# A change to a kernel

A Trainium2 kernel in raw Bass. Each change is traced through the code before it is run; then its result is given, and at the end why.

## The inputs

The reference program's inputs, by name, type and shape:

~~~text
x: float32 [100000, 64]
src: int32 [50000]
dst: int32 [50000]
edge_attr_64: float32 [50000, 64]
L0_gnn_eps: float32 [1]
L1_gnn_W1: float32 [3, 64, 128]
L1_gnn_b1: float32 [3, 128]
L1_gnn_gamma: float32 [3, 128]
L1_gnn_beta: float32 [3, 128]
L1_gnn_W2: float32 [3, 128, 64]
L1_gnn_b2: float32 [3, 64]
L1_gnn_eps: float32 [3]
L2_gnn_WQ: float32 [64, 64]
L2_gnn_bQ: float32 [64]
L2_gnn_WK: float32 [64, 64]
L2_gnn_bK: float32 [64]
L2_gnn_WE: float32 [64, 64]
L2_gnn_bE: float32 [64]
L2_gnn_WV: float32 [64, 64]
L2_gnn_bV: float32 [64]
L3_gnn_W: float32 [64, 128]
L3_gnn_gamma: float32 [64]
L3_gnn_beta: float32 [64]
L3_gnn_running_mean: float32 [64]
L3_gnn_running_var: float32 [64]
~~~

## The kernel

This version passes the check below. Parts that the changes do not touch are left out, as marked.

~~~python
import concourse.bass as bass
from concourse import mybir
from contextlib import ExitStack, contextmanager
FP32 = mybir.dt.float32
INT32 = mybir.dt.int32
BF16 = mybir.dt.bfloat16
FP16 = mybir.dt.float16
ALU = mybir.AluOpType
ACT = mybir.ActivationFunctionType
AX = mybir.AxisListType
P = 128
N_NODES, N_EDGES, D, HID, HEADS = 100000, 50000, 64, 128, 8
CH = 16
CHUNK = P * CH
STEPS = 25
# ... lines 16 to 22 left out
QT = 4
ESTEPS = -(-TILES // (2 * QT))
COLS = 400
# ... lines 26 to 30 left out
WT = 4
NODE_SPLIT = N_EDGES // 400
GROUP = 8
RING_GROUPS = 10
# ... lines 35 to 38 left out
class Stage:
# ... lines 40 to 44 left out
    def sem(self, name):
        self.sems.append(self.nc.alloc_semaphore(name=f"{self.name}_{name}"))
        return self.sems[-1]
    def pair(self, name):
        return [self.sem(f"{name}0"), self.sem(f"{name}1")]
    def sb(self, name, shape, dt=FP32):
        return self.ctx.enter_context(self.nc.sbuf_tensor(f"{self.name}_{name}", shape, dt))
    def ps(self, name, shape):
        return self.ctx.enter_context(self.nc.psum_tensor(f"{self.name}_{name}", shape, FP32))
    def block(self):
        return self.nc.Block()
# ... lines 56 to 60 left out
def wait(eng, sem, value):
    if not (isinstance(value, int) and value <= 0):
        eng.wait_ge(sem, value)
def loop(eng, steps, step, peel_last=False):
    step(0)
    with eng.Fori(1, steps - peel_last) as i:
        step(i)
    if peel_last:
        step(steps - 1)
def chunk(table, c):
    return table[bass.ds(c * CHUNK, CHUNK), :].rearrange("(p j) f -> p j f", p=P)
def flat_chunk(table, c):
    return table[bass.ds(c * CHUNK, CHUNK), :].rearrange("(p j) f -> p (j f)", p=P)
def setup(nc, st, I, C, src_rows, dst_rows):
    stage, loaded, built, turned = (st.sem(x) for x in ("stg_filled", "params_loaded", "consts_built", "turned"))
    rows_loaded, rows_stored, cols_ready = st.sem("rows_loaded"), st.sem("rows_stored"), st.sem("cols_ready")
    var_ready, std_ready, dve_done = st.sem("var_ready"), st.sem("std_ready"), st.sem("dve_done")
    NB = COLS // 4
    rows = [st.sb(f"idx_rows{k}", [NB, 4, P], INT32) for k in range(2)]
# ... lines 80 to 110 left out
    with st.block() as block:
        @block.gpsimd
        def _(pool):
# ... lines 114 to 118 left out
            nc.gpsimd.memset(C["lower"][:, :], 1.0).then_inc(stage, 1)
# ... lines 120 to 129 left out
        def _(sp):
            sp.wait_ge(stage, 9)
            for k, name in enumerate(("src", "dst")):
                whole = I[name][0:full * P].rearrange("(t e) -> t e", e=P)
                sp.dma_start(rows[k][:, 0:3, :], whole[0:3 * NB, :].rearrange("(b t) e -> t b e", b=3)).then_inc(rows_loaded, 16)
                sp.dma_start(rows[k][0:full - 3 * NB, 3, :], whole[3 * NB:full, :]).then_inc(rows_loaded, 16)
                sp.dma_start(rows[k][full - 3 * NB:full - 3 * NB + 1, 3, 0:tail], row1(I[name][full * P:N_EDGES])).then_inc(rows_loaded, 16)
            for to, of in loads:
                sp.dma_start(to, of).then_inc(loaded, 16)
            sp.wait_ge(rows_loaded, 96)
            for k, table in enumerate((src_rows, dst_rows)):
                sp.dma_start(table.rearrange("(b t) e -> t b e", b=4), rows[k][:, :, :]).then_inc(rows_stored, 16)
            sp.wait_ge(rows_stored, 32)
            sp.wait_ge(loaded, 16 * NL)
        @block.tensor
        def _(pe):
            pe.wait_ge(built, 2)
            for k in range(2):
                pe.wait_ge(cols_ready, k + 1)
                for b in range(4):
                    last = nc.tensor.transpose(cols_ps[k][:, b * NB:(b + 1) * NB], rows_f[k][:, b, :], C["iden"][0:NB, 0:NB])
                last.then_inc(turned, 1)
            pe.wait_ge(loaded, 16 * NL)
            nc.tensor.transpose(w3_ps[:, 0:D], w3[:, :], C["iden"][0:D, 0:D]).then_inc(turned, 1)
        @block.vector
        def _(dve):
            dve.wait_ge(rows_loaded, 96)
            for k in range(2):
                nc.vector.tensor_copy(rows_f[k][:, :, :], rows[k][:, :, :]).then_inc(cols_ready, 1)
            for k, name in enumerate(("src", "dst")):
                dve.wait_ge(turned, k + 1)
                nc.vector.tensor_copy(C[name + "_f"][:, :], cols_ps[k][:, 0:COLS])
                nc.vector.tensor_copy(C[name + "_i"][:, :], cols_ps[k][:, 0:COLS])
            dve.wait_ge(stage, 9)
            nc.vector.tensor_copy(C["spare"][:, :], C["spare_i"][:, :])
# ... lines 165 to 168 left out
            nc.vector.tensor_scalar(var, var, BN_EPS, None, ALU.add).then_inc(var_ready, 1)
# ... lines 170 to 174 left out
        def _(act):
            act.wait_ge(var_ready, 1)
            nc.scalar.activation(C["ec"][:, 3 * D:4 * D], C["ec"][:, 3 * D:4 * D], ACT.Sqrt).then_inc(std_ready, 1)
def plan(nc, st, I, C, dst_rows):
    loaded, loaded2, laid, tail, summed, packed = (st.sem(x) for x in ("loaded", "loaded2", "laid", "tail", "summed", "packed"))
    rel_done = st.sem("rel_done")
    NB, W = COLS // 4, WINDOWS
    rows = st.sb("rows", [NB, 4, P], INT32)
# ... lines 183 to 194 left out
    with st.block() as block:
        @block.sync
        def _(sp):
            sp.dma_start(rows[:, :, :], dst_rows.rearrange("(b t) e -> t b e", b=4)).then_inc(loaded, 16)
            sp.dma_start(a[:, :], I["dst"].rearrange("(p j) -> p j", j=COLS)).then_inc(loaded, 16)
            sp.dma_start(b[:, :], I["dst"].rearrange("(p j) -> p j", j=COLS)).then_inc(loaded, 16)
            sp.wait_ge(loaded, 48)
            n = NODE_SPLIT - 1
            sp.dma_start(b[0:n, :], I["dst"][1:1 + n * COLS].rearrange("(p j) -> p j", j=COLS)).then_inc(loaded2, 16)
            sp.dma_start(b[n:n + 1, 0:COLS - 1], I["dst"][1 + n * COLS:N_EDGES].rearrange("(p j) -> p j", p=1)).then_inc(loaded2, 16)
            sp.wait_ge(loaded2, 32)
        @block.gpsimd
        def _(pool):
            nc.gpsimd.iota(thr_i[:, :], pattern=[[WIN, W + 1]], base=0, channel_multiplier=0).then_inc(laid, 1)
            nc.gpsimd.iota(lo_i[:, :], pattern=[[GROUP, CHUNKS], [0, WPC]], base=-GROUP, channel_multiplier=0).then_inc(laid, 1)
            nc.gpsimd.iota(hi_i[:, :], pattern=[[GROUP, CHUNKS], [0, WPC]], base=2 * GROUP - WT, channel_multiplier=0).then_inc(laid, 1)
            nc.gpsimd.iota(C["place_i"][:, :], pattern=[[1, NPP], [NPP, P]], base=0, channel_multiplier=0).then_inc(laid, 1)
        @block.tensor
        def _(pe):
            pe.wait_ge(tail, 12)
            for k in range(8):
                ps = full if k < 4 else begun
                last = nc.tensor.matmul(ps[:, 0:W + 1], C["ones_sq"][0:NB, :], below[k][:, :], start=k % 4 == 0, stop=k % 4 == 3)
            last.then_inc(summed, 1)
            pe.wait_ge(packed, 1)
            nc.tensor.matmul(verdict[:, 0:4], C["ones_sq"][:, :], bad[:, :], start=True, stop=True).then_inc(summed, 1)
        @block.vector
        def _(dve):
# ... lines 223 to 230 left out
            dve.wait_ge(loaded, 48)
# ... lines 232 to 264 left out
            def window_targets(w):
                _, firsts = nc.values_load_multi_w_load_instructions(t0_i[0:1, bass.ds(w, 4)], engines=[mybir.EngineType.DVE], min_val=0, max_val=COLS - WT,
# ... lines 267 to 274 left out
            nc.vector.tensor_tensor(rel, rel, thr_i[:, 0:W].unsqueeze(2).to_broadcast([P, W, WT]), ALU.subtract).then_inc(rel_done, 1)
def window_sum(nc, st, C, base_table, h_table=None, messages=None):
# ... lines 277 to 282 left out
    admitted = st.sem("admitted")
# ... lines 284 to 296 left out
    def ring_part(i, s, part):
        tiles = bass.ds(((2 * i + s) % RING_GROUPS) * GROUP, GROUP)
# ... lines 299 to 304 left out
    with st.block() as block:
        @block.sync
        def _(sp):
            def load(i, s):
                wait(sp, t_stored[s], 16 * i)
                sp.dma_start(base[s][:, :, :], windows(base_table, 2 * i + s)).then_inc(base_loaded[s], 16)
            def step(i, last):
                for s in range(2):
                    wait(sp, t_ready[s], i + 1)
                    sp.dma_start(windows(base_table, 2 * i + s), base[s][:, :, :]).then_inc(t_stored[s], 16)
                    if not last:
                        load(i + 1, s)
            load(0, 0)
            load(0, 1)
            pairs(sp, step)
            for s in range(2):
                sp.wait_ge(t_stored[s], 16 * STEPS)
        @block.gpsimd
        def _(pool):
            def step(i, last):
                for s in range(2):
                    if messages is not None:
                        wait(pool, r_done[s], i)
                        group = messages[bass.ds((2 * i + s) * (GROUP // QT), GROUP // QT), :, :].rearrange("q p f -> p q f")
                        pool.dma_start(raw[s][:, :, :].rearrange("p (q t) f -> p q (t f)", t=QT), group).then_inc(gathered[s], 16)
                        continue
                    wait(pool, idx_ready[s], i + 1)
                    wait(pool, r_done[s], i)
                    nc.gpsimd.sem_inc(admitted, 1)
                    for k in range(GROUP):
                        pool.indirect_dma_start(out=raw[s][:, k, :], out_offset=None, in_=h_table,
                                                in_offset=bass.IndirectOffsetOnAxis(ap=gi[s][:, k:k + 1], axis=0)).then_inc(gathered[s], 16)
            pairs(pool, step)
        @block.scalar
        def _(act):
            def columns(i, s):
                wait(act, gathered[s], GATHERED * i)
                nc.scalar.copy(gi[s][:, :], C["src_i"][:, bass.ds((2 * i + s) * GROUP, GROUP)]).then_inc(idx_ready[s], 1)
            def windows_of(i, s):
                wait(act, hot_ready[1], 2 * i + s - 1)
                nc.scalar.copy(rel[s][:, :], C["rel"][:, bass.ds((2 * i + s) * WPC * WT, WPC * WT)]).then_inc(rel_ready[s], 1)
            def split(i, s):
                wait(act, gathered[s], GATHERED * (i + 1))
                wait(act, hot_used[1], 2 * i + s - 2)
                nc.scalar.copy(ring_part(i, s, 0), raw[s][:, :, :]).then_inc(hi_done[s], 1)
                wait(act, r_done[s], i + 1)
                nc.scalar.copy(ring_part(i, s, 1), rest[s][:, :, :]).then_inc(mid_done[s], 1)
            def step(i, last):
                for s in range(2):
                    if not last and messages is None:
                        columns(i + 1, s)
                    if not (last and s):
                        split(*G1(i, s))
                        windows_of(*G1(i, s))
# ... lines 359 to 365 left out
        def _(dve):
# ... lines 367 to 380 left out
            def combine(i, s):
# ... lines 382 to 384 left out
                nc.vector.tensor_tensor(total, total, agg[s][:, :, 0:D], ALU.add).then_inc(half_added[s], 1)
                wait(dve, half_added[s], i + 1)
                nc.vector.tensor_tensor(total, total, agg[s][:, :, D:2 * D], ALU.add).then_inc(t_ready[s], 1)
            def step(i, last):
                for s in range(2):
                    if not (last and s):
                        remainder(*G1(i, s))
                    one_hot(i, s, 0)
                    if not (last and s):
                        low(*G1(i, s))
                    one_hot(i, s, 1)
                    if s or not (isinstance(i, int) and i == 0):
                        combine(i - 1 + s, 1 - s)
# ... lines 398 to 400 left out
            combine(STEPS - 1, 1)
        @block.tensor
        def _(pe):
            def step(i, last):
                for s in range(2):
# ... lines 406 to 408 left out
                    for r in range(2):
                        wait(pe, hot_ready[r], 2 * i + s + 1)
                        for j in range(HW):
                            w = (2 * i + s) * WPC + r * HW + j
                            _, at = nc.values_load_multi_w_load_instructions(
                                C["ring_off"][0:1, bass.ds(w * WT, WT)], engines=[mybir.EngineType.PE], min_val=0, max_val=RT - 1,
                                skip_runtime_bounds_check_because="the plan takes them modulo the ring")
                            for k in range(NPP):
                                to = agg[s][:, (r * HW + j) * NPP + k, :]
                                for t in range(WT):
                                    ones = hot[r][:, j * WT + t, k * P:(k + 1) * P]
                                    nc.tensor.matmul(to, ones, ring_hm[:, bass.ds(at[t], 1), :], start=t == 0, stop=False)
# ... lines 421 to 464 stand in the diff
                             "std_ready", "rstd_ready", "h_ready", "base_ready", "h_stored", "base_stored"))
    kept = st.pair("kept")
    x = [st.sb(f"x{s}", [P, CH, D]) for s in range(2)]
    xc = [st.sb(f"xc{s}", [P, CH, D]) for s in range(2)]
    sq = [st.sb(f"sq{s}", [P, CH, D]) for s in range(2)]
    h = [st.sb(f"h{s}", [P, CH, D]) for s in range(2)]
# ... lines 471 to 473 left out
    wide = lambda t: t[:, :].unsqueeze(2).to_broadcast([P, CH, D])
    with st.block() as block:
        @block.sync
        def _(sp):
            def step(i):
                for s in range(2):
                    wait(sp, used[s], i)
                    if add_source:
                        wait(sp, kept[s], i)
                    c = 2 * i + s
                    if padded or not isinstance(i, int) or c < NODE_CHUNKS:
                        sp.dma_start(x[s][:, :, :], chunk(source, c)).then_inc(loaded[s], 16)
                    elif c == NODE_CHUNKS:
                        rows = source[c * CHUNK:N_NODES, :].rearrange("(p j) f -> p j f", j=CH)
                        sp.dma_start(x[s][0:NODE_PARTS, :, :], rows).then_inc(loaded[s], 16)
                    else:
                        sp.dma_start(x[s][:, :, :], chunk(source, s)).then_inc(loaded[s], 16)
            loop(sp, STEPS, step, peel_last=True)
        @block.vector
        def _(dve):
            def step(i):
                for s in range(2):
                    wait(dve, loaded[s], 16 * i + 16)
                    wait(dve, h_ready[s], i)
                    nc.vector.tensor_reduce(s1[s][:, :], x[s][:, :, :], AX.X, ALU.add).then_inc(summed[s], 1)
                    wait(dve, summed[s], i + 1)
                    nc.vector.tensor_scalar(mean[s][:, :], s1[s][:, :], 1.0 / D, None, ALU.mult).then_inc(mean_ready[s], 1)
# ... lines 501 to 504 left out
                    nc.vector.sem_inc(used[s], 1)
                for s in range(2):
                    wait(dve, squared[s], i + 1)
                    nc.vector.tensor_reduce(s2[s][:, :], sq[s][:, :, :], AX.X, ALU.add).then_inc(ssum[s], 1)
                    wait(dve, ssum[s], i + 1)
                    nc.vector.tensor_scalar(var[s][:, :], s2[s][:, :], 1.0 / D, LN_EPS, ALU.mult, ALU.add).then_inc(var_ready[s], 1)
                for s in range(2):
# ... lines 512 to 515 left out
                    nc.vector.scalar_tensor_tensor(h[s][:, :, :], xc[s][:, :, :], 0.0, wide(rstd[s]), ALU.max, ALU.mult).then_inc(h_ready[s], 1)
                    if add_source:
                        wait(dve, h_ready[s], i + 1)
                        wait(dve, kept[s], i + 1)
                        nc.vector.scalar_tensor_tensor(base[s][:, :, :], h[s][:, :, :], eps_col, base[s][:, :, :], ALU.mult, ALU.add).then_inc(base_ready[s], 1)
            loop(dve, STEPS, step)
        @block.scalar
        def _(act):
            def step(i):
# ... lines 525 to 527 left out
                for s in range(2) if add_source else ():
                    wait(act, base_stored[s], 16 * i)
                    nc.scalar.copy(base[s][:, :, :], x[s][:, :, :]).then_inc(kept[s], 1)
# ... lines 531 to 533 left out
                for s in range(2):
                    wait(act, h_ready[s], i + 1)
                    act.dma_start(chunk(h_table, 2 * i + s), h[s][:, :, :]).then_inc(h_stored[s], 16)
# ... lines 537 to 543 left out
            for s in range(2):
                act.wait_ge(h_stored[s], 16 * STEPS)
                if base_table is not None:
                    act.wait_ge(base_stored[s], 16 * STEPS)
def batch_stats(nc, st, C, table, l):
    loaded, used = st.pair("t_loaded"), st.pair("t_used")
    added, summed, tail = st.pair("added"), st.sem("summed"), st.sem("tail")
    zeroed, mm, std_ready = st.sem("zeroed"), st.sem("mm"), st.sem("std_ready")
# ... lines 552 to 556 left out
    cols = st.sb("cols", [P, 8])
# ... lines 558 to 561 left out
    with st.block() as block:
        @block.sync
        def _(sp):
            def step(i):
                for s in range(2):
                    wait(sp, used[s], i)
                    wait(sp, added[s], i)
                    sp.dma_start(t[s][:, :], flat_chunk(table, 2 * i + s)).then_inc(loaded[s], 16)
            loop(sp, STEPS, step)
        @block.tensor
        def _(pe):
            nc.tensor.matmul(gram[:, 0:P], C["zeros"][:, :], C["zeros"][:, :], start=True, stop=False)
            def step(i):
                for s in range(2):
                    wait(pe, loaded[s], 16 * i + 16)
                    c = 2 * i + s
                    n = P if not isinstance(i, int) or c < NODE_CHUNKS else NODE_PARTS if c == NODE_CHUNKS else 0
                    for q in range(CH // 2) if n else ():
                        two = t[s][0:n, q * PAIR:(q + 1) * PAIR]
                        last = nc.tensor.matmul(gram[:, 0:P], two, two, start=False, stop=False)
                    if n:
                        last.then_inc(used[s], 1)
# ... lines 584 to 596 left out
        def _(dve):
# ... lines 598 to 605 left out
            def step(i):
                for s in range(2):
                    c = 2 * i + s
                    n = P if not isinstance(i, int) or c < NODE_CHUNKS else NODE_PARTS if c == NODE_CHUNKS else 0
                    if n:
                        wait(dve, loaded[s], 16 * i + 16)
                        wait(dve, added[s], i)
                        nc.vector.tensor_tensor(acc[s][0:n, :], acc[s][0:n, :], t[s][0:n, :], ALU.add).then_inc(added[s], 1)
# ... lines 614 to 637 left out
        def _(act):
            act.wait_ge(tail, 8)
            nc.scalar.activation(cols[:, 2:3], cols[:, 2:3], ACT.Sqrt).then_inc(std_ready, 1)
def mlp(nc, st, C, table, l, h_table=None, base_table=None, eps_col=None, residual=None, out=None):
    final = out is not None
    loaded, t_used = st.pair("t_loaded"), st.pair("t_used")
    x_loaded, x_used = st.pair("x_loaded"), st.pair("x_used")
    y_stored, b_stored, y_ready, b_ready = st.pair("y_stored"), st.pair("b_stored"), st.pair("y_ready"), st.pair("b_ready")
    units = lambda n: [[st.sem(f"{n}{s}{r}") for r in range(2)] for s in range(2)]
    turned, tt_ready, hid_ps_ready, hid_ready, y_ps_ready, y_done = (
        units(n) for n in ("turned", "tt_ready", "hid_ps_ready", "hid_ready", "y_ps_ready", "y_done"))
    high_ready, rest_ready, middle_ready, low_ready, w2_split = (*(units(n) for n in ("high_ready", "rest_ready", "middle_ready", "low_ready")), st.sem("w2_split"))
# ... lines 650 to 661 left out
    w1, w2, b2 = C["w1"][l], C["w2"][l], C["b2"][l]
    PAIR, HALF = 2 * D, CHW // 2
    UNITS = [(s, r) for s in range(2) for r in range(2)]
    with st.block() as block:
        @block.sync
        def _(sp):
            def step(i):
# ... lines 669 to 677 stand in the diff
            def turn(i, s, r):
                wait(pe, loaded[s], 16 * i + 16)
                wait(pe, tt_ready[1 - s][r], i + s)
                for q in range(4):
                    lo = r * HALF + q * PAIR
                    last = nc.tensor.transpose(t_ps[r][:, q * P:(q + 1) * P], t[s][:, lo:lo + PAIR], C["iden"][:, :])
                last.then_inc(turned[s][r], 1)
# ... lines 685 to 700 left out
            def step(i, first, last):
                for k, (s, r) in enumerate(UNITS):
                    if k < 3:
                        turn(i, *UNITS[k + 1])
                    elif not last:
                        turn(i + 1, *UNITS[0])
                    hidden(i, s, r)
                    if k > 1:
                        output(i, *UNITS[k - 2])
                    elif not first:
                        output(i - 1, *UNITS[k + 2])
# ... lines 712 to 720 left out
        def _(act):
            def relu(i, s, r):
                wait(act, hid_ps_ready[s][r], i + 1)
                wait(act, low_ready[1 - s][r], i + s)
                for e in range(2):
                    last = nc.scalar.activation(hid[r][:, e, :], hid_ps[r][e][:, :], ACT.Relu, bias=C["bn_shift"][:, 0:1], scale=C["bn_scale"][:, 0:1])
                last.then_inc(hid_ready[s][r], 1)
            def split(i, s, r):
                wait(act, hid_ready[s][r], i + 1)
                wait(act, y_ps_ready[1 - s][r], i + s)
                nc.scalar.copy(hid_part[r][0][:, :, :], hid[r][:, :, :]).then_inc(high_ready[s][r], 1)
                wait(act, rest_ready[s][r], i + 1)
                nc.scalar.copy(hid_part[r][1][:, :, :], hid[r][:, :, :]).then_inc(middle_ready[s][r], 1)
            def step(i):
                for s, r in UNITS:
                    relu(i, s, r)
                    split(i, s, r)
            loop(act, STEPS, step)
        @block.vector
        def _(dve):
# ... lines 741 to 751 left out
            def finish(i, s, r):
                wait(dve, y_ps_ready[s][r], i + 1)
                half = slice(r * HALF, (r + 1) * HALF)
                if final:
                    wait(dve, x_loaded[s], 16 * i + 16)
                elif r == 0:
                    wait(dve, b_stored[s], 16 * i)
                if r == 0:
                    wait(dve, y_stored[s], 16 * i)
                yh = y[s][:, half]
                nc.vector.tensor_tensor(yh.rearrange("p (k f) -> p k f", f=D), y_ps[r][:, :].rearrange("p (k f) -> p k f", f=D),
                                        b2[:, :].unsqueeze(1).to_broadcast([P, 8, D]), ALU.add).then_inc(y_done[s][r], 1)
                if final:
                    wait(dve, y_done[s][r], i + 1)
                    nc.vector.tensor_tensor(b[s][:, half], yh, b[s][:, half], ALU.add).then_inc(b_ready[s], 1)
                else:
                    wait(dve, y_done[s][r], i + 1)
                    nc.vector.tensor_scalar(b[s][:, half], yh, eps_col, None, ALU.mult).then_inc(b_ready[s], 1)
            def step(i, first, last):
                for k, (s, r) in enumerate(UNITS):
                    if k < 3:
                        evict(i, *UNITS[k + 1])
                    elif not last:
                        evict(i + 1, *UNITS[0])
                    split(i, s, r)
                    if k > 1:
                        finish(i, *UNITS[k - 2])
                    elif not first:
                        finish(i - 1, *UNITS[k + 2])
# ... lines 781 to 789 left out
            evict(0, *UNITS[0])
            step(0, True, False)
            with dve.Fori(1, STEPS - 1) as i:
                step(i, False, False)
            step(STEPS - 1, False, True)
            finish(STEPS - 1, *UNITS[2])
# ... lines 796 to 810 stand in the diff
                    pool.wait_ge(b_stored[s], 16 * STEPS)
def edges(nc, st, C, kind, h_table, base_table, rows_dram, gather_cols, target, edge_attr=None, messages=None):
    scatters = messages is None
    K = len(gather_cols)
    WIDE = K * D
    gathered = [st.pair(f"gathered_{name}") for name in gather_cols]
    admitted = st.sem("admitted")
    scattered, g_idx, s_idx = st.pair("scattered"), st.pair("gather_idx"), st.pair("scatter_idx")
    rows_loaded, eq_ready, merged_ps, merged_ready = (st.pair(x) for x in ("rows_loaded", "eq_ready", "merged_ps", "merged_ready"))
    msg_stored, zeros_stored = st.pair("msg_stored"), st.sem("zeros_stored")
    if scatters:
# ... lines 822 to 827 stand in the diff
    gi = [[st.sb(f"gi{s}{g}", [P, QT], INT32) for g in range(K)] for s in range(2)]
    tiles = lambda c: bass.ds(c * QT, QT)
    if K == 2:
        turned, gt_ready, prod_ps, read, act_in, act_out, msg_ready, worked = (
            st.pair(x) for x in ("turned", "gt_ready", "prod_ps", "prod_read", "act_in", "act_out", "msg_ready", "worked"))
        GT = [st.sb(f"GT{s}", [P, QT * P]) for s in range(2)]
# ... lines 834 to 838 left out
    if kind == "attention":
        scored = st.pair("scored")
        ea_loaded, et_ready = st.pair("ea_loaded"), st.pair("et_ready")
# ... lines 842 to 849 left out
    if kind == "conv":
        diff_ready = st.pair("diff_ready")
# ... lines 852 to 854 left out
    with st.block() as block:
        @block.sync
        def _(sp):
            def attributes(i, s):
                wait(sp, turned[s], i)
                first = (2 * i + s) * QT
                if not isinstance(i, int):
                    sp.dma_start(ea[s][:, :, :], edge_attr[bass.ds(first * P, QT * P), :].rearrange("(t p) f -> p t f", p=P)).then_inc(ea_loaded[s], 16 * QT)
# ... lines 863 to 868 left out
            def load(i, s):
                if scatters:
                    wait(sp, eq_ready[s], i)
                    sp.dma_start(rows[s][:, :, :], rows_dram[tiles(2 * i + s), :].rearrange("(a t) e -> a t e", a=1).partition_broadcast(P)).then_inc(rows_loaded[s], 16)
                if kind == "attention":
                    attributes(i, s)
            def store(i, s):
                wait(sp, msg_ready[s], i + 1)
                sp.dma_start(messages[bass.ds(2 * i + s, 1), :, :].rearrange("a p f -> p (a f)"), msg[s][:, :, :].rearrange("p t f -> p (t f)")).then_inc(msg_stored[s], 16)
            def step(i):
                for s in range(2):
                    load(i, s)
                    if not scatters and (s or not (isinstance(i, int) and i == 0)):
                        store(i - 1 + s, 1 - s)
# ... lines 883 to 893 left out
        def _(pool):
            def gather(i, s, k):
# ... lines 896 to 899 left out
                for g in range(K):
                    pool.indirect_dma_start(out=G[s][:, k, g * D:(g + 1) * D], out_offset=None, in_=h_table,
                                            in_offset=bass.IndirectOffsetOnAxis(ap=gi[s][g][:, k:k + 1], axis=0)).then_inc(gathered[g][s], 16)
            def scatter(i, s, k):
                if k == 0:
                    wait(pool, s_idx[s], i + 1)
                    wait(pool, merged_ready[s], i + 1)
                    wait(pool, scattered[1 - s], 16 * QT * (i + s))
                else:
                    wait(pool, scattered[s], 16 * (QT * i + k))
                nc.gpsimd.sem_inc(admitted, 1)
                pool.indirect_dma_start(out=base_table, out_offset=bass.IndirectOffsetOnAxis(ap=si[s][:, k:k + 1], axis=0),
                                        in_=merged[s][:, k, :], in_offset=None, compute_op=ALU.add).then_inc(scattered[s], 16)
            for k in range(QT):
                gather(0, 0, k)
            def step(i):
                for s in range(2):
                    if not scatters:
                        for k in range(QT):
                            gather(i + s, 1 - s, k)
                        continue
                    for k in range(QT):
                        gather(i + s, 1 - s, k)
                        if s or not (isinstance(i, int) and i == 0):
                            scatter(i - 1 + s, 1 - s, k)
            loop(pool, ESTEPS, step)
            for k in range(QT) if scatters else ():
                scatter(ESTEPS - 1, 1, k)
            for s in range(2) if scatters else ():
                pool.wait_ge(scattered[s], 16 * QT * ESTEPS)
            for g in range(K):
                pool.wait_ge(gathered[g][0], 16 * QT * (ESTEPS + 1))
        @block.scalar
        def _(act):
            def gather_columns(i, s):
                wait(act, g_free[s], i)
# ... lines 936 to 944 stand in the diff
                nc.scalar.copy(GT[s][:, :], gt_ps[:, :]).then_inc(gt_ready[s], 1)
                if kind == "attention":
                    nc.scalar.copy(ET[s][:, :], et_ps[:, 0:2 * P]).then_inc(et_ready[s], 1)
            gather_columns(0, 0)
            if K == 2:
                gather_columns(0, 1)
            def step(i):
                for s in range(2):
                    if K == 1:
                        gather_columns(i + s, 1 - s)
# ... lines 955 to 963 stand in the diff
                    if kind == "conv":
                        nc.scalar.activation(sg[s][:, :, :], z[s][:, :, :], ACT.Sigmoid).then_inc(act_out[s], 1)
            loop(act, ESTEPS, step)
        @block.tensor
        def _(pe):
            def merge(i, s):
                wait(pe, eq_ready[s], i + 1)
                wait(pe, merged_ready[s], i)
                if K == 2:
# ... lines 973 to 975 left out
                for k in range(QT):
                    last = nc.tensor.matmul(m_ps[s][:, k * D:(k + 1) * D], eq[s][:, k, :], msg[s][:, k, :], start=True, stop=True)
                last.then_inc(merged_ps[s], 1)
            def turn(i, s):
                wait(pe, gt_ready[1 - s], i + s)
                if kind == "attention":
                    for g in range(K):
# ... lines 983 to 1006 left out
            def step(i):
                for s in range(2):
                    if K == 2:
                        turn(i, s)
                        products(i, s)
                    if scatters:
                        merge(i, s)
            loop(pe, ESTEPS, step)
        @block.vector
        def _(dve):
            def equal(i, s):
                wait(dve, rows_loaded[s], 16 * i + 16)
# ... lines 1019 to 1024 stand in the diff
                nc.vector.tensor_copy(merged[s][:, :, :].rearrange("p t f -> p (t f)"), m_ps[s][:, 0:QT * D]).then_inc(merged_ready[s], 1)
            def msg_free(i, s):
                wait(dve, *((merged_ps[s], i) if scatters else (msg_stored[s], 16 * i)))
            def attention(i, s):
                wait(dve, prod_ps[s], i + 1)
                bias = C["kvqe_b"]
                for x in range(2):
                    nc.vector.tensor_tensor(kvq[s][:, 2 * x:2 * x + 2, :], kvq_ps[x][:, 0:6 * D].rearrange("p (t f) -> p t f", t=2),
                                            bias[:, 0:3 * D].unsqueeze(1).to_broadcast([P, 2, 3 * D]), ALU.add)
                    last = nc.vector.tensor_tensor(ee[s][:, x:QT:2, :], e_ps[x][:, 0:2 * D].rearrange("p (t f) -> p t f", t=2),
                                                   bias[:, 3 * D:4 * D].unsqueeze(1).to_broadcast([P, 2, D]), ALU.add)
# ... lines 1036 to 1038 left out
                nc.vector.tensor_tensor(q, kvq[s][:, :, 0:D], q, ALU.mult).then_inc(worked[s], 1)
                wait(dve, worked[s], 2 * i + 1)
                nc.vector.scalar_tensor_tensor(ee[s][:, :, :], q, float((D // HEADS) ** -0.5), ee[s][:, :, :], ALU.mult, ALU.mult).then_inc(worked[s], 1)
                wait(dve, worked[s], 2 * i + 2)
                nc.vector.tensor_reduce(score[s][:, :], ee[s][:, :, :].rearrange("p t (h d) -> p (t h) d", h=HEADS), AX.X, ALU.add).then_inc(scored[s], 1)
# ... lines 1044 to 1047 left out
                for k in range(QT):
                    last = nc.vector.tensor_tensor(msg[s][:, k, :].rearrange("p (h d) -> p h d", h=HEADS),
                                                   kvq[s][:, k, D:2 * D].rearrange("p (h d) -> p h d", h=HEADS),
                                                   ex[s][:, k * HEADS:(k + 1) * HEADS].unsqueeze(2).to_broadcast([P, HEADS, D // HEADS]), ALU.mult)
                last.then_inc(msg_ready[s], 1)
            def difference(i, s):
                for g in range(K):
                    wait(dve, gathered[g][s], 16 * QT * (i + 1))
                nc.vector.tensor_tensor(G[s][:, :, D:2 * D], G[s][:, :, D:2 * D], G[s][:, :, 0:D], ALU.subtract).then_inc(diff_ready[s], 1)
            def convolution(i, s):
                wait(dve, prod_ps[s], i + 1)
                row = lambda k: C["ec"][:, k * D:(k + 1) * D].unsqueeze(1).to_broadcast([P, QT, D])
                nc.vector.tensor_tensor(z[s][:, :, :], z_ps[:, 0:QT * D].rearrange("p (t f) -> p t f", t=QT), row(0), ALU.subtract).then_inc(read[s], 1)
                wait(dve, read[s], i + 1)
                nc.vector.tensor_tensor(z[s][:, :, :], z[s][:, :, :], row(1), ALU.mult).then_inc(worked[s], 1)
                wait(dve, worked[s], i + 1)
                nc.vector.tensor_tensor(z[s][:, :, :], z[s][:, :, :], row(2), ALU.add).then_inc(act_in[s], 1)
                wait(dve, act_out[s], i + 1)
                msg_free(i, s)
                nc.vector.tensor_tensor(msg[s][:, :, :], z[s][:, :, :], sg[s][:, :, :], ALU.mult).then_inc(msg_ready[s], 1)
            def step(i):
                for s in range(2):
                    if scatters:
                        equal(i, s)
                    if kind == "attention":
                        attention(i, s)
                    if kind == "conv":
# ... lines 1075 to 1080 stand in the diff
    ctx = ExitStack()
    with ctx:
        sb = lambda name, shape, dt=FP32: ctx.enter_context(nc.sbuf_tensor(name, shape, dt))
        table = lambda name: nc.dram_tensor(name, (ROWS, D), FP32, kind="Internal").ap()
        h_table, sum_table, x_table = table("h_table"), table("sum_table"), table("x_table")
        messages = nc.dram_tensor("messages", (COLS // QT, P, QT * D), FP32, kind="Internal").ap()
        src_rows, dst_rows = (nc.dram_tensor(n, (COLS, P), INT32, kind="Internal").ap() for n in ("src_rows", "dst_rows"))
        C = {n: sb(n, [P, P]) for n in ("iden", "lower", "zeros", "ones_sq")}
# ... lines 1089 to 1095 stand in the diff
        C["bn"] = sb("bn", [P, 12])
        C["bn_scale"], C["bn_shift"] = sb("bn_scale", [P, 1]), sb("bn_shift", [P, 1])
        C["eps1"] = sb("eps1", [P, 4])
        C["we"], C["kvq"], C["kvqe_b"] = sb("we", [P, D]), sb("kvq", [P, 3 * D]), sb("kvqe_b", [P, 4 * D])
        C["w3"], C["ec"] = sb("w3", [P, D]), sb("ec", [P, 4 * D])
        eps = lambda k: C["eps1"][:, k:k + 1]
        names = (f"stage{n}" for n in range(99))
        def run(f, *a, **k):
            with Stage(nc, next(names)) as st:
                f(nc, st, *a, **k)
        run(setup, I, C, src_rows, dst_rows)
# ... lines 1107 to 1113 stand in the diff
            else:
                run(window_sum, C, table, h_table=h_table)
# ... lines 1116 to 1123 stand in the diff
                sum_edges(sum_table, general)
                run(batch_stats, C, sum_table, l)
                if l < 2:
                    run(mlp, C, sum_table, l, h_table=h_table, base_table=sum_table, eps_col=eps(l + 2))
                else:
                    run(mlp, C, sum_table, l, residual=x_table, out=out)
            run(layernorm, C, out, h_table)
            run(edges, C, "attention", h_table, out, dst_rows, ["src", "dst"], "dst", edge_attr=I["edge_attr_64"], messages=None if general else messages)
            if not general:
                run(window_sum, C, out, messages=messages)
            run(layernorm, C, out, h_table)
            run(edges, C, "conv", h_table, out, src_rows, ["src", "dst"], "src")
            nc.all_engine_barrier()
        unfit = nc.values_load(C["unfit"][0:1, 0:1], min_val=0, max_val=1 << 20)
        with nc.If(unfit == 0):
            program(general=False)
        with nc.Else():
            program(general=True)
_INS = ["x", "src", "dst", "edge_attr_64", "L0_gnn_eps", "L1_gnn_W1", "L1_gnn_b1", "L1_gnn_gamma", "L1_gnn_beta",
# ... lines 1143 to 1145 left out
def kernel(**inputs):
# ... lines 1147 to 1150 left out
    arrays, I = {}, {}
    for name in _INS:
        a = _np.ascontiguousarray(inputs[name])
        arrays[f"in_{name}"] = a
        I[name] = nc.dram_tensor(f"in_{name}", a.shape, mybir.dt.from_np(a.dtype), kind="ExternalInput").ap()
# ... lines 1156 to 1159 left out
~~~

## The check

Each version is built for the chip and then run in the instruction-level simulator with its race detector on. The run must end, and the outputs must be finite and agree with the reference within bounds. A version can fail by a data race, a semaphore race, a deadlock, NaN or inf, wrong values, a read of memory that it has not written, or a refusal by the build. The simulator fills memory that was never written with NaN and refuses most reads of bytes that still belong to an earlier tile. The race detector takes semaphore waits and drains, with what follows from them, as order. Queue order serves between TensorE's matmuls and transposes, except in the row-tile case below; on another engine it does not order a compute instruction's write after an earlier compute instruction's read, whatever the distance. It also counts as data races, when nothing orders them, two engines on one PSUM bank and 32-partition quadrant, reads included; two matmuls from different row tiles of one tiling mode into one bank and quadrant; and two Pool instructions in which different Q7 cores both read or both write the same 16 partitions, the cores being counted from each operand's start partition. A wait on an engine's compute instruction covers its earlier compute instructions. Most reads of SBUF or PSUM bytes last written under another tensor's name are refused, padding included.

## Change 1, to the kernel above

~~~diff
--- before.py
+++ after.py
@@ -421,44 +421,6 @@
                                     mm = nc.tensor.matmul(to[:, D:2 * D], ones, ring_l[:, bass.ds(at[t], 1), :], start=False, stop=t == WT - 1)
                         mm.then_inc(hot_used[r], 1)
             pairs(pe, step)
-def duplicates(nc, st, C, rows_dram, name):
-    loaded, equal, masked, counted, used = (st.pair(x) for x in ("rows_loaded", "equal", "masked", "counted", "rows_used"))
-    done = st.sem("scatter_cols")
-    rows = [st.sb(f"row_bc{s}", [P, QT, P], INT32) for s in range(2)]
-    eq = [st.sb(f"eq{s}", [P, QT, P]) for s in range(2)]
-    count = st.sb("count", [P, COLS])
-    dist = st.sb("dist", [P, COLS])
-    with st.block() as block:
-        @block.sync
-        def _(sp):
-            def step(i):
-                for s in range(2):
-                    wait(sp, used[s], i)
-                    sp.dma_start(rows[s][:, :, :], rows_dram[bass.ds((2 * i + s) * QT, QT), :].rearrange("(a t) e -> a t e", a=1).partition_broadcast(P)).then_inc(loaded[s], 16)
-            loop(sp, COLS // QT // 2, step)
-        @block.vector
-        def _(dve):
-            def step(i):
-                for s in range(2):
-                    cols = C[name + "_f"][:, bass.ds((2 * i + s) * QT, QT)].unsqueeze(2).to_broadcast([P, QT, P])
-                    wait(dve, loaded[s], 16 * i + 16)
-                    wait(dve, counted[s], i)
-                    nc.vector.tensor_tensor(eq[s][:, :, :], rows[s][:, :, :], cols, ALU.is_equal).then_inc(used[s], 1)
-                for s in range(2):
-                    wait(dve, used[s], i + 1)
-                    nc.vector.tensor_tensor(eq[s][:, :, :], eq[s][:, :, :], C["lower"][:, :].unsqueeze(1).to_broadcast([P, QT, P]), ALU.mult).then_inc(masked[s], 1)
-                for s in range(2):
-                    wait(dve, masked[s], i + 1)
-                    nc.vector.tensor_reduce(count[:, bass.ds((2 * i + s) * QT, QT)], eq[s][:, :, :], AX.X, ALU.add).then_inc(counted[s], 1)
-            loop(dve, COLS // QT // 2, step)
-            for s in range(2):
-                dve.wait_ge(counted[s], COLS // QT // 2)
-            nc.vector.tensor_scalar(count[:, :], count[:, :], 0.0, None, ALU.is_gt).then_inc(done, 1)
-            nc.vector.tensor_scalar(dist[:, :], C[name + "_f"][:, :], -1.0, C["spare"][:, 0:1], ALU.mult, ALU.add).then_inc(done, 1)
-            dve.wait_ge(done, 2)
-            nc.vector.tensor_tensor(dist[:, :], dist[:, :], count[:, :], ALU.mult).then_inc(done, 1)
-            dve.wait_ge(done, 3)
-            nc.vector.tensor_tensor(C["scatter_" + name][:, :], dist[:, :], C[name + "_f"][:, :], ALU.add)
 def layernorm(nc, st, C, source, h_table, base_table=None, eps_col=None, add_source=False):
     loaded, used, summed, mean_ready, centred, squared, ssum, var_ready, std_ready, rstd_ready, h_ready, base_ready, h_stored, base_stored = (
         st.pair(x) for x in ("x_loaded", "x_used", "summed", "mean_ready", "centred", "squared", "ssum", "var_ready",
@@ -669,9 +631,6 @@
                 for s in range(2):
                     wait(sp, t_used[s], 2 * i)
                     sp.dma_start(t[s][:, :], flat_chunk(table, 2 * i + s)).then_inc(loaded[s], 16)
-                    if final:
-                        wait(sp, y_stored[s], 16 * i)
-                        sp.dma_start(b[s][:, :], flat_chunk(residual, 2 * i + s)).then_inc(x_loaded[s], 16)
             loop(sp, STEPS, step)
         @block.tensor
         def _(pe):
@@ -796,15 +755,22 @@
             finish(STEPS - 1, *UNITS[3])
         @block.gpsimd
         def _(pool):
+            def residual_rows(i, s):
+                pool.dma_start(b[s][:, :], flat_chunk(residual, 2 * i + s)).then_inc(x_loaded[s], 16)
             def step(i):
                 for s in range(2):
                     wait(pool, b_ready[s], 2 * i + 2)
                     if final:
                         pool.dma_start(flat_chunk(out, 2 * i + s), b[s][:, :]).then_inc(y_stored[s], 16)
+                        if not isinstance(i, int) or i + 1 < STEPS:
+                            wait(pool, y_stored[s], 16 * (i + 1))
+                            residual_rows(i + 1, s)
                     else:
                         pool.dma_start(flat_chunk(h_table, 2 * i + s), y[s][:, :]).then_inc(y_stored[s], 16)
                         pool.dma_start(flat_chunk(base_table, 2 * i + s), b[s][:, :]).then_inc(b_stored[s], 16)
-            loop(pool, STEPS, step)
+            for s in range(2) if final else ():
+                residual_rows(0, s)
+            loop(pool, STEPS, step, peel_last=True)
             for s in range(2):
                 pool.wait_ge(y_stored[s], 16 * STEPS)
                 if not final:
@@ -822,6 +788,9 @@
         rows = [st.sb(f"row_bc{s}", [P, QT, P], INT32) for s in range(2)]
         eq = [st.sb(f"eq{s}", [P, QT, P]) for s in range(2)]
         si = [st.sb(f"si{s}", [P, QT], INT32) for s in range(2)]
+        before = [st.sb(f"before{s}", [P, QT, P]) for s in range(2)]
+        count, dist = ([st.sb(f"{x}{s}", [P, QT]) for s in range(2)] for x in ("count", "dist"))
+        masked, counted, placed = (st.pair(x) for x in ("masked", "counted", "placed"))
         merged = [st.sb(f"merged{s}", [P, QT, D]) for s in range(2)]
         m_ps = [st.ps(f"m_ps{s}", [P, 512]) for s in range(2)]
     G = [st.sb(f"G{s}", [P, QT, WIDE]) for s in range(2)]
@@ -936,9 +905,6 @@
                 for g, name in enumerate(gather_cols):
                     last = nc.scalar.copy(gi[s][g][:, :], C[name + "_i"][:, tiles(2 * i + s)])
                     last.then_inc(g_idx[s], 1) if g == K - 1 else None
-            def scatter_columns(i, s):
-                wait(act, scattered[s], 16 * QT * i)
-                nc.scalar.copy(si[s][:, :], C["scatter_" + target][:, tiles(2 * i + s)]).then_inc(s_idx[s], 1)
             def turned_rows(i, s):
                 wait(act, turned[s], i + 1)
                 wait(act, prod_ps[s], i)
@@ -955,9 +921,6 @@
                     if K == 2:
                         turned_rows(i, s)
                         gather_columns(i + 1, s)
-                    if scatters:
-                        scatter_columns(i, s)
-                    if K == 2:
                         wait(act, act_in[s], i + 1)
                     if kind == "attention":
                         nc.scalar.activation(ex[s][:, :], score[s][:, :], ACT.Exp).then_inc(act_out[s], 1)
@@ -1019,6 +982,20 @@
                 wait(dve, merged_ps[s], i)
                 cols = C[target + "_f"][:, tiles(2 * i + s)].unsqueeze(2).to_broadcast([P, QT, P])
                 nc.vector.tensor_tensor(eq[s][:, :, :], rows[s][:, :, :], cols, ALU.is_equal).then_inc(eq_ready[s], 1)
+            def scatter_rows(i, s):
+                col = C[target + "_f"][:, tiles(2 * i + s)]
+                wait(dve, eq_ready[s], i + 1)
+                nc.vector.tensor_tensor(before[s][:, :, :], eq[s][:, :, :], C["lower"][:, :].unsqueeze(1).to_broadcast([P, QT, P]), ALU.mult).then_inc(masked[s], 1)
+                wait(dve, masked[s], i + 1)
+                nc.vector.tensor_reduce(count[s][:, :], before[s][:, :, :], AX.X, ALU.add).then_inc(counted[s], 1)
+                wait(dve, counted[s], i + 1)
+                nc.vector.tensor_scalar(count[s][:, :], count[s][:, :], 0.0, None, ALU.is_gt).then_inc(placed[s], 1)
+                nc.vector.tensor_scalar(dist[s][:, :], col, -1.0, C["spare"][:, 0:1], ALU.mult, ALU.add).then_inc(placed[s], 1)
+                wait(dve, placed[s], 3 * i + 2)
+                nc.vector.tensor_tensor(dist[s][:, :], dist[s][:, :], count[s][:, :], ALU.mult).then_inc(placed[s], 1)
+                wait(dve, placed[s], 3 * i + 3)
+                wait(dve, scattered[s], 16 * QT * i)
+                nc.vector.tensor_tensor(si[s][:, :], dist[s][:, :], col, ALU.add).then_inc(s_idx[s], 1)
             def evict(i, s):
                 wait(dve, merged_ps[s], i + 1)
                 wait(dve, scattered[s], 16 * QT * i)
@@ -1075,6 +1052,7 @@
                         difference(i, s)
                         convolution(i, s)
                     if scatters:
+                        scatter_rows(i, s)
                         evict(i, s)
             loop(dve, ESTEPS, step)
 def build(nc, I, out, stop=None):
@@ -1089,7 +1067,7 @@
         C["ones"] = sb("ones", [P, 2])
         C["spare_i"], C["spare"] = sb("spare_i", [P, 1], INT32), sb("spare", [P, 1])
         for n in ("src", "dst"):
-            C[n + "_f"], C[n + "_i"], C["scatter_" + n] = sb(n + "_f", [P, COLS]), sb(n + "_i", [P, COLS], INT32), sb("scatter_" + n, [P, COLS], INT32)
+            C[n + "_f"], C[n + "_i"] = sb(n + "_f", [P, COLS]), sb(n + "_i", [P, COLS], INT32)
         C["w1"] = [sb(f"w1_{l}", [P, HID]) for l in range(3)]
         C["w2"] = [sb(f"w2_{l}", [HID, D]) for l in range(3)]
         C["b2"] = [sb(f"b2_{l}", [P, D]) for l in range(3)]
@@ -1107,7 +1085,6 @@
         C["place_i"], C["place"] = sb("place_i", [P, WIN], INT32), sb("place", [P, WIN], FP16)
         C["rel"], C["ring_off"], C["unfit"] = sb("rel", [P, WINDOWS * WT]), sb("ring_off", [1, WINDOWS * WT], INT32), sb("unfit", [1, 1], INT32)
         run(plan, I, C, dst_rows)
-        run(duplicates, C, src_rows, "src")
         def sum_edges(table, general):
             if general:
                 run(edges, C, "sum", h_table, table, dst_rows, ["src"], "dst")
@@ -1116,8 +1093,7 @@
         def program(general):
             nc.all_engine_barrier()
             if general:
-                run(duplicates, C, dst_rows, "dst")
-            run(layernorm, C, I["x"], h_table, x_table, eps(0), add_source=True)
+                run(layernorm, C, I["x"], h_table, x_table, eps(0), add_source=True)
             sum_edges(x_table, general)
             run(layernorm, C, x_table, h_table, sum_table, eps(1))
             for l in range(3):
~~~

### Trace

1. The diff, hunk by hunk.
- The stage `duplicates` goes, with its buffers `rows`, `eq`, `count`, `dist` and five pairs of semaphores plus `done`.
- `mlp`, SP: the residual load into `b[s]` goes, with its wait on `y_stored[s]`.
- `mlp`, Pool: `residual_rows` loads `b[s]` and raises `x_loaded[s]`; the loop becomes `peel_last=True`.
- `edges`, allocations: `before`, `count`, `dist` and pairs `masked`, `counted`, `placed`, under `if scatters`.
- `edges`, ACT: `scatter_columns` goes; the wait on `act_in` moves under the earlier `if K == 2`.
- `edges`, DVE: `scatter_rows` computes `si[s]` and raises `s_idx[s]`; it is called before `evict`.
- `build`: `C["scatter_*"]` goes; the `src` run of `duplicates` goes.
- `program`: the `dst` run of `duplicates` goes, and the first `layernorm` line is indented one level further.

2. Are any names left without a definition? `duplicates` was called twice, and both calls are removed. `C["scatter_" + name]` was written in `duplicates` and read in `scatter_columns`, both removed. `C["spare"]` and `C["lower"]` are still written in `setup`, by `tensor_copy(C["spare"]...)` and by the Pool memset with unseen lines after it. No printed reference dangles.

3. `mlp` with `final`, slot s. Before the loop Pool issues `residual_rows(0, s)`, so `x_loaded[s]` reaches 16. DVE `finish(0, s, 0)` needs `x_loaded[s] >= 16`; it adds into `b[s]` and `b_ready[s]` reaches 2 after both halves. Pool step(0) waits for 2, stores `out`, then waits `y_stored[s] >= 16` and loads rows for chunk 2 + s. The wait covers the store's read of `b[s]`, so the load may overwrite it. The middle trip i = 12 waits for 26 on `b_ready`, then 208 on `y_stored`, and raises `x_loaded` to 224, which `finish(13)` wants as 16*13 + 16 = 224.

4. Last trips of that loop. `loop` runs step(0), Fori from 1 below 24, then step(24) as an int. For i = 23 a load for 24 is issued; for i = 24 the test `i + 1 < STEPS` is 25 < 25, false. No load runs past the table. Could Pool block the loop across slots? Its wait on `b_ready[1]` follows the load for slot 0, and DVE reaches slot 1 of trip i without the slot 0 load of trip i + 1. SP needs only `t_used` now. Nothing in this circle closes on itself.

5. `edges`, first trip of `scatter_rows(0, s)`. `eq_ready[s] >= 1` orders the compare before the mask multiply. `masked[s] >= 1` orders the multiply before the reduce, and `counted[s] >= 1` orders the reduce before `is_gt`. Two instructions raise `placed[s]` to 2, waited as 3*0 + 2; the product raises it to 3, waited as 3*0 + 3. For i = 5 the values are 17 and 18. The waits agree with the increments, and every increment of `placed` comes from DVE in queue order.

6. Are the reused buffers ordered on the next trip? `before[s]` is read by the reduce, covered by the wait on `counted`. `count[s]` is last read by the product, covered by the wait on `placed`. `dist[s]` is last read by the instruction that raises `s_idx[s]`, which DVE does not wait for. The next trip's `wait(dve, eq_ready[s], i + 1)` is on a later DVE instruction, and the check says that a wait covers the engine's earlier ones. The following write of `dist[s]` comes after it, so the hazard is closed.

7. `eq[s]` has two readers now: PE's `merge` and the mask multiply. The next `equal` waits `merged_ps[s] >= i` for PE, and the multiply was waited for through `masked`. `si[s]` is read by the scatters, and its rewrite waits `scattered[s] >= 64 * i`, with QT = 4. Pool's `scatter` at k = 0 waits for `s_idx[s] >= i + 1`. `evict` already waits on `scattered` by the same amount, so the new wait adds no circle: the scatters of trip i - 1 do not need trip i of DVE. Operands are SBUF on DVE, with one `[P, 1]` scalar at fp32; fp32 to int32 output of whole numbers below 2^24 is exact by the Trainium skill's page on VectorE.

8. ACT in `edges`: with K = 2 the wait on `act_in` stays before the activation. With K = 1 the old code had no such wait either. The removed wait on `scattered` guarded only ACT's write of `si`, which has moved to DVE along with its wait.

9. Space: `before` adds 2 * 4 * 128 * 4 = 4096 bytes per partition in scattering stages, and `count` and `dist` 64 bytes. The two `scatter_` tables release 2 * 1600 = 3200 bytes. The growth is about 960 bytes against a total that the left out lines do not let one form.

10. Now `program`. After the change the text is:
`if general:` followed by `run(layernorm, C, I["x"], h_table, x_table, eps(0), add_source=True)`, and then `sum_edges(x_table, general)` one level out. Does the `general=False` program still write `x_table` and `h_table` before it reads them?

11. In that program the layernorm is not traced at all. `sum_edges(x_table, False)` goes to `run(window_sum, C, table, h_table=h_table)`. There SP runs `load(0, 0)`, a DMA from `windows(base_table, 0)`, with `base_table` being `x_table`. Pool runs `indirect_dma_start(... in_=h_table ...)` for the gathers. Both are `kind="Internal"` DRAM tensors from `table(...)`. The printed writers of `h_table` are `layernorm` and non-final `mlp`, both later here; `x_table` is written by the missing layernorm, then by `window_sum` itself after it has loaded. `setup` and `plan` are given neither table.

12. Could an earlier branch have written them? `nc.If(unfit == 0)` runs `program(general=False)`, and `nc.Else()` runs the other; only one is taken, so the layernorm in the Else body does not help. The deciding value `unfit` comes from `plan`, whose verdict lines are partly left out. The windowed path is the one that `unfit == 0` selects, for destinations that suit the windows. On the Else path, the layernorm runs and the rest traced above holds.

13. What would the bytes be? Never written DRAM is NaN in the simulator. The first base load moves it into SBUF and the gathers bring NaN rows of `h_table` to `raw[s]`, so NaN would go on through the ring and sums if the run were not stopped at the read.

14. Weighing. The moved residual load, the in-stage scatter columns and the dropped ACT step all close by their waits. The indentation of the first layernorm does not: on the windowed path `x_table` and `h_table` are read before any write, on every schedule. The first event is the read of never written memory in `window_sum`; NaN in the output is its consequence and the second candidate. The forecast is a failure by that read, unless the check's inputs take the general path.

Verdict before the run: it reads memory that it has not written, or goes out of bounds (chance of passing: 4 in 100).

### Result

The version produced NaN or inf.

~~~text
NonfiniteError: x_table has 131072 nan elements, 100%
~~~

## Trying a fix

Steps 10 to 13 found it: the first `layernorm` fell under `if general:`. The message's `x_table` is the `base_table` of `window_sum`; 131072 is one chunk, CHUNK * D = 2048 * 64, and all of it is NaN. Both programs need that call, so only its guard must go.

~~~diff
--- before.py
+++ after.py
@@ -1093,6 +1093,5 @@
         def program(general):
             nc.all_engine_barrier()
-            if general:
-                run(layernorm, C, I["x"], h_table, x_table, eps(0), add_source=True)
+            run(layernorm, C, I["x"], h_table, x_table, eps(0), add_source=True)
             sum_edges(x_table, general)
             run(layernorm, C, x_table, h_table, sum_table, eps(1))
~~~

The windowed program again fills `x_table` and `h_table` before `window_sum` loads them, and `duplicates` stays removed. The run now reaches the final `mlp` and the `conv` edges, whose moved residual load and `scatter_rows` close by their waits on `y_stored`, `placed` and `scattered`. The remaining risk is SBUF space, about 960 bytes more per partition in scattering stages, though the failing version already got through the build, or a race the early NaN hid. Chance of passing: 91 in 100.

The patched version passed the check.

The pass confirms that the unguarded first `layernorm` cures the fault on the path that the check's inputs take, the windowed one; the patched version was not run on a chip. It adds no wait and keeps the change whole, since only the guard on the first `layernorm` and its extra indentation go. The scattering edges that only the general program has, `sum` with one gather column and `attention`, were built but not run, so `scatter_rows` is unproven there.

## Why change 1 failed

The rule comes from the check: memory that was never written holds NaN, so each `kind="Internal"` table has to be written before it is read, whichever branch of `nc.If(unfit == 0)` is taken. Before the change `run(duplicates, C, dst_rows, "dst")` alone stood under `if general:`, and the layernorm one level out ran on both paths.

On a chip the same read would return leftover bytes and the layernorm result would be missing, so the code settles that the output is wrong there (not run).

The trace in hindsight. The cause was reached in steps 10 to 12. The reported form differs from the first candidate of step 14, which expected the run to stop at "the read of never written memory"; the message is a `NonfiniteError` on one chunk's worth of `x_table`, the NaN bytes of step 13, and it does not name the output, as the second candidate would have it. Step 12 rested on left-out lines for `unfit`; the message settles that the windowed path ran. The unwritten `h_table` of step 11 is not named by the message; the patched version cures it by the same line.

To carry over. When a hunk deletes one stage from a conditional, check what the next line becomes under that `if`: for each branch, list who writes each internal table before its first read.
